# A change to a kernel

A Trainium2 kernel in raw Bass. Each change is traced through the code before it is run; then its result is given, and at the end why.

## The kernel

This version passes the check below. Parts that the changes do not touch are left out, as marked.

~~~python
from contextlib import ExitStack
import concourse.bass as bass
from concourse import mybir
F32 = mybir.dt.float32
I32 = mybir.dt.int32
ALU = mybir.AluOpType
ACT = mybir.ActivationFunctionType
AX = mybir.AxisListType
SCRATCH = 8704
P = 128
BANK = 512
EPS_LN = 1e-5
EPS_DENOM = 1e-6
FAR = 4096.0
def pipeline(eng, tiles, depth, step, peel=0):
    first = max(depth + depth % 2, peel)
    for t in range(first):
        step(t, t % 2, [k for k in range(depth) if k <= t])
    loops = (tiles - first) // 2
    with eng.Fori(0, loops) as i:
        for u in range(2):
            step(2 * i + (first + u), (first + u) % 2, list(range(depth)))
    for t in range(first + 2 * loops, tiles + depth - 1):
        step(t, t % 2, [k for k in range(depth) if t - k < tiles])
def wait(eng, sem, value):
    if isinstance(value, int) and value <= 0:
        return
    eng.wait_ge(sem, value)
def build(nc, x, ctxT, rows, cols, w0, wup, wdn, wq, keys, demb, uemb, wkv, wqc, woc,
          wgate, w1, w2, b1, b2, out):
    T, _, D = x.shape
    KC = D // P
    IC = wdn.shape[1]
    HID = IC * P
    HEADS, NK, TOP = 4, 64, 8
    NX = HID // NK
    PAIRS = TOP * TOP
    GRID = HID + PAIRS
    E = w1.shape[1]
    SLOTS = T + E - 1
    with ExitStack() as ctx:
        sorted_rows = nc.dram_tensor("sorted_rows", (SLOTS * P, D + 2), F32, kind="Internal").ap()
        def sb(name, shape, dt=F32):
            return ctx.enter_context(nc.sbuf_tensor(name, shape, dt))
        def sem(name):
            return ctx.enter_context(nc.semaphore(name))
        banks = [ctx.enter_context(nc.psum_tensor(f"bank{i}", [P, BANK], F32)) for i in (0, 1)]
        table_dots = ctx.enter_context(nc.psum_tensor("table_dots", [P, HID], F32))
        banks += [None, None]
        banks += [ctx.enter_context(nc.psum_tensor(f"bank{i}", [P, BANK], F32)) for i in (4, 5, 6, 7)]
        banks[2] = table_dots[:, 0:BANK]
        banks[3] = table_dots[:, BANK:HID]
        ROW = D + 2
        xs = sb("xs", [P, T, ROW])
        ctxb = sb("ctxb", [P, 2, KC, P])
        NR = rows.shape[1]
        rowb = sb("rowb", [P, NR])
        colb = sb("colb", [P, KC])
        gate = sb("gate", [P, 4])
        ident = sb("ident", [P, P])
        ones = sb("ones", [P, P])
        neg_half = sb("neg_half", [P, 1])
        wkvs = sb("wkvs", [P, KC, 2 * D])
        wqcs = sb("wqcs", [P, KC, D])
        wocs = sb("wocs", [P, KC, D])
        region1 = sb("region1", [P, E * KC * HID])
        region2 = sb("region2", [P, max(E * IC * D, 4 * HEADS * GRID)])
        region3 = sb("region3", [P, SCRATCH])
        def carve(region, at, *shape):
            n = 1
            for s in shape:
                n *= s
            names = " ".join("abcd"[:len(shape)])
            v = region[:, at:at + n]
            if len(shape) > 1:
                v = v.rearrange(f"p ({names}) -> p {names}", **dict(zip("abcd", shape)))
            return v, at + n
# ... lines 78 to 85 left out
        at2 = 0
        grid, at2 = carve(region2, at2, 2, HEADS, GRID)
        picked, at2 = carve(region2, at2, 2, HEADS, GRID)
        stats = sb("stats", [P, 2, 6])
        mv = sb("mv", [P, 2, 2])
        ve = sb("ve", [P, 2])
        rstd = sb("rstd", [P, 2])
        xn = sb("xn", [P, 2, D])
        xT = sb("xT", [P, 2, KC, P])
        at3 = 0
        w0s, at3 = carve(region3, at3, KC, D)
        tqs, at3 = carve(region3, at3, 2, KC, P)
        vws, at3 = carve(region3, at3, 2, D)
        prob, at3 = carve(region3, at3, 2, P)
        probT, at3 = carve(region3, at3, 2, P)
        u_buf, at3 = carve(region3, at3, 2, D)
        r_buf, at3 = carve(region3, at3, 2, D)
# ... lines 103 to 113 left out
        cand, _ = carve(region3, SCRATCH - 2 * HEADS * PAIRS, 2, HEADS, PAIRS)
# ... lines 115 to 123 left out
        at3 = 0
        kvb, at3 = carve(region3, at3, 2, 2 * D)
        kvs, at3 = carve(region3, at3, 2, KC, D)
        q1T, at3 = carve(region3, at3, 2, KC, P)
        aoTs, at3 = carve(region3, at3, 2, KC, P)
        audio, at3 = carve(region3, at3, 2, D)
        qb, at3 = carve(region3, at3, 2, D)
        kexp, at3 = carve(region3, at3, 2, D)
        krel, at3 = carve(region3, at3, 2, D)
        qexp, at3 = carve(region3, at3, 2, D)
        qrel, at3 = carve(region3, at3, 2, D)
        k1, at3 = carve(region3, at3, 2, D)
        q1, at3 = carve(region3, at3, 2, D)
        den, at3 = carve(region3, at3, 2, D)
        ao, at3 = carve(region3, at3, 2, D)
        res, at3 = carve(region3, at3, 2, D)
        assert at3 <= SCRATCH
        at3 = 0
        w1s = region1[:, :].rearrange("p (e k m) -> p e k m", e=E, k=KC)
        w2s = region2[:, 0:E * IC * D].rearrange("p (e m d) -> p e m d", e=E, m=IC)
        logits, at3 = carve(region3, at3, T, E)
        shifted, at3 = carve(region3, at3, T, E)
        onehot, at3 = carve(region3, at3, E, T)
        before, at3 = carve(region3, at3, E, T)
        places, at3 = carve(region3, at3, E, T)
        ranked, at3 = carve(region3, at3, T, E)
        fits, at3 = carve(region3, at3, E, T)
        slot_cmp, at3 = carve(region3, at3, SLOTS, E)
        top_logit, at3 = carve(region3, at3, T)
        exp_sum, at3 = carve(region3, at3, T)
        first_best, at3 = carve(region3, at3, T)
        place_f, at3 = carve(region3, at3, T)
        onehot_sum, at3 = carve(region3, at3, E)
        counts, at3 = carve(region3, at3, E)
        slots_of, at3 = carve(region3, at3, E)
        slot_end, at3 = carve(region3, at3, E)
        row_base, at3 = carve(region3, at3, E)
        slot_e, at3 = carve(region3, at3, SLOTS)
        b1s, at3 = carve(region3, at3, E, IC)
        b2s, at3 = carve(region3, at3, E * D)
        rows_in, at3 = carve(region3, at3, 2, ROW)
        h_pre, at3 = carve(region3, at3, HID)
        hTd, at3 = carve(region3, at3, 2, HID)
        rows_out, at3 = carve(region3, at3, 2, D)
        rows_late, at3 = carve(region3, at3, 2, ROW)
# ... lines 169 to 180 left out
        mv2 = sb("mv2", [P, 2, 2])
        ve2 = sb("ve2", [P, 2])
        rstd2 = sb("rstd2", [P, 2])
        col = 0
        def row(n):
            nonlocal col
            col += n
            return rowb[:, col - n:col]
        r_b0, r_bkv, r_bq, r_bo, r_gamma, r_beta = row(D), row(2 * D), row(D), row(D), row(D), row(D)
        r_bgate, r_gates = row(E), row(4)
        assert col == NR
        waits_taken = sem("waits_taken")
        def held(eng, s, value):
            if isinstance(value, int) and value <= 0:
                return
            eng.wait_ge(s, value)
            eng.sem_inc(waits_taken, 1)
        ld_x = [sem(f"ld_x{q}") for q in range(2)]
        ld_ca = [sem(f"ld_ca{q}") for q in range(2)]
        ld_cc = [sem(f"ld_cc{q}") for q in range(2)]
# ... lines 201 to 208 left out
        simw_mm = sem("simw_mm")
        simw_done = sem("simw_done")
        def sems(prefix, names):
            return {n: sem(f"{prefix}_{n}") for n in names.split()}
        a = sems("a", "ve rstd xn xT xTs tq tqs vw vws sc mx ex ri pt pts o u r x")
        b = sems("b", "ve rstd xn xT xTs sim simS mx cand ext t8 nm d8 e8 z rz grid dots "
                      "pick pickx ex zz act sum1 sum2 tail last st sts up act2 y x")
        c = sems("c", "ve rstd xn ab xT xTs kv kvb kex k1 kvm kvms ks q qb qex q1 qT qTs den dene deni "
                      "num ao aoT aoTs oo r ve2 rstd2 n ga be x")
# ... lines 218 to 226 left out
        def ln_stats(dve, src, q, n, v):
            dve.bn_stats(stats[:, q, :], src).then_inc(ln_bn, 1)
            held(dve, ln_bn, n + 1)
            dve.bn_aggr(mv[:, q, :], stats[:, q, :]).then_inc(ln_ag, 1)
            dve.wait_ge(ln_ag, n + 1)
            dve.tensor_scalar(ve[:, q:q + 1], mv[:, q, 1:2], EPS_LN, None, ALU.add).then_inc(v, 1)
        def ln_apply(dve, dst, src, q, s, rs, done):
            dve.wait_ge(rs, s + 1)
            dve.tensor_scalar(dst, src, mv[:, q, 0:1], rstd[:, q:q + 1], ALU.subtract, ALU.mult)\
               .then_inc(done, 1)
        def ln_rstd(pool, q, s, v, rs):
            pool.wait_ge(v, s + 1)
            pool.tensor_tensor(rstd[:, q:q + 1], ve[:, q:q + 1], neg_half[:, :], ALU.pow).then_inc(rs, 1)
        def tile_of(t):
            return bass.ds(t, 1)
        def loads(t, q):
            return 8 * (t - q) + 16
        def x_at(t):
            return xs[:, tile_of(t), 0:D].rearrange("p a d -> p (a d)")
# ... lines 246 to 252 left out
            def load_a(t, q, live):
                wait(sp, ln_bn, t - 1)
                sp.dma_start(x_at(t), x[tile_of(t)].rearrange("a p d -> (a p) d")).then_inc(ld_x[q], 16)
                wait(sp, a["vw"], t - 1)
                sp.dma_start(ctxb[:, q], ctxT[tile_of(t)].rearrange("a p k n -> (a p) k n")).then_inc(ld_ca[q], 16)
            pipeline(sp, T, 2, lambda t, q, live: load_a(t, q, live) if 0 in live else None)
            def load_c(t, q, live):
                if isinstance(t, int):
                    sp.wait_ge(a["vw"], T)
                wait(sp, c["kv"], t - 1)
                sp.dma_start(ctxb[:, q], ctxT[tile_of(t)].rearrange("a p k n -> (a p) k n")).then_inc(ld_cc[q], 16)
            pipeline(sp, T, 2, lambda t, q, live: load_c(t, q, live) if 0 in live else None)
            sp.wait_ge(d["scat"], 16 * T)
            def load_rows(t, q, live):
                if 0 in live:
                    wait(sp, f["xn"], t - 1)
                    sp.dma_start(rows_in[:, q], sorted_rows[bass.ds(t * P, P), :]).then_inc(ld_row[q], 16)
                if 1 in live:
                    s, r = t - 1, 1 - q
                    wait(sp, f["yo"], s - 1)
                    sp.dma_start(rows_late[:, r], sorted_rows[bass.ds(s * P, P), :]).then_inc(ld_late[r], 16)
            pipeline(sp, SLOTS, 2, load_rows, peel=4)
        @block.gpsimd
        def _(pool):
# ... lines 277 to 296 left out
            def step_a(t, q, live):
                if 0 in live:
                    ln_rstd(pool, q, t, a["ve"], a["rstd"])
            pipeline(pool, T, 5, step_a)
            def grids(t, q):
                pool.wait_ge(b["simS"], t + 1)
                wait(pool, b["ex"], HEADS * (t - 1))
                for h in range(HEADS):
                    pool.tensor_tensor(
                        grid[:, q, h, 0:HID].rearrange("p (a b) -> p a b", b=NK),
                        simS[:, q, h * NK:h * NK + NX].unsqueeze(2).to_broadcast([P, NX, NK]),
                        simS[:, q, BANK // 2 + h * NK:BANK // 2 + (h + 1) * NK].unsqueeze(1).to_broadcast([P, NX, NK]),
                        ALU.add).then_inc(b["grid"], 1)
            def sum_heads(s, q):
                for h in (0, 2):
                    pool.wait_ge(b["act"], HEADS * s + h + 2)
                    pool.tensor_tensor(picked[:, q, h], picked[:, q, h], picked[:, q, h + 1], ALU.add)\
                        .then_inc(b["sum1"], 1)
                pool.wait_ge(b["sum1"], 2 * s + 2)
                pool.tensor_tensor(picked[:, q, 0], picked[:, q, 0], picked[:, q, 2], ALU.add)\
                    .then_inc(b["sum2"], 1)
            def step_b(t, q, live):
                if 0 in live:
                    ln_rstd(pool, q, t, b["ve"], b["rstd"])
                if 2 in live:
                    sum_heads(t - 2, q)
                if 0 in live:
                    grids(t, q)
            pipeline(pool, T, 4, step_b)
            def step_c(t, q, live):
                if 0 in live:
                    ln_rstd(pool, q, t, c["ve"], c["rstd"])
                    pool.wait_ge(c["xn"], t + 1)
                    wait(pool, c["r"], t - 1)
                    pool.tensor_tensor(audio[:, q], xn[:, q], r_bo, ALU.add).then_inc(c["ab"], 1)
                if 2 in live:
                    pool.wait_ge(c["ve2"], t - 1)
                    pool.tensor_tensor(rstd2[:, q:q + 1], ve2[:, q:q + 1], neg_half[:, :], ALU.pow)\
                        .then_inc(c["rstd2"], 1)
            pipeline(pool, T, 3, step_c)
            def step_d(t, q, live):
                if 0 in live:
                    ln_rstd(pool, q, t, d["ve"], d["rstd"])
# ... lines 340 to 342 left out
            for t in range(T):
                pool.indirect_dma_start(out=sorted_rows, out_offset=bass.IndirectOffsetOnAxis(ap=place[:, t:t + 1], axis=0),
                                        in_=xs[:, t, :], in_offset=None).then_inc(d["scat"], 16)
            def step_f(t, q, live):
                if 0 in live:
                    ln_rstd(pool, q, t, f["ve"], f["rstd"])
                if 2 in live:
                    held(pool, f["yo"], t - 1)
                    pool.indirect_dma_start(
                        out=out.rearrange("t p d -> (t p) d"),
                        out_offset=bass.IndirectOffsetOnAxis(ap=token[:, q:q + 1], axis=0),
                        in_=rows_out[:, q], in_offset=None, bounds_check=T * P - 1, oob_is_err=False)\
                        .then_inc(sent[q], 16)
# ... lines 356 to 359 left out
        def _(dve):
            dve.wait_ge(consts, 4)
            def step_a(t, q, live):
# ... lines 363 to 385 left out
                if 4 in live:
                    dve.wait_ge(a["r"], s + 1)
                    dve.tensor_tensor(x_at(s), x_at(s), r_buf[:, q], ALU.add).then_inc(a["x"], 1)
                if 1 in live:
                    dve.wait_ge(a["xT"], t)
                    dve.tensor_copy(xT[:, 1 - q].rearrange("p k n -> p (k n)"), banks[0][:, 0:D]).then_inc(a["xTs"], 1)
            dve.wait_ge(ld_a, 64)
            dve.wait_ge(gates_done, 1)
            dve.wait_ge(d["iota"], 4)
# ... lines 395 to 405 left out
            def pick(s, r, h):
                if h == 0:
                    dve.wait_ge(b["dots"], s + 1)
                    wait(dve, b["st"], s - 1)
                dve.wait_ge(b["grid"], HEADS * s + h + 1)
                least = top[:, r, h, TOP - 1:TOP]
                dve.scalar_tensor_tensor(out=picked[:, r, h, 0:HID], in0=grid[:, r, h, 0:HID], scalar=least,
                                         in1=table_dots[:, :], op0=ALU.is_ge, op1=ALU.mult).then_inc(b["pick"], 1)
                dve.scalar_tensor_tensor(out=picked[:, r, h, HID:GRID], in0=grid[:, r, h, HID:GRID], scalar=least,
                                         in1=table_dots[:, HID - 1:HID].to_broadcast([P, PAIRS]),
                                         op0=ALU.is_ge, op1=ALU.mult).then_inc(b["pick"], 1)
            def weigh(s, r, h):
                dve.wait_ge(b["ex"], HEADS * s + h + 1)
                dve.tensor_tensor(picked[:, r, h], picked[:, r, h], grid[:, r, h], ALU.mult).then_inc(b["zz"], 1)
            def step_b(t, q, live):
# ... lines 421 to 442 left out
                    dve.tensor_copy(xT[:, q].rearrange("p k n -> p (k n)"), banks[0][:, 0:D]).then_inc(b["xTs"], 1)
# ... lines 444 to 459 left out
                    dve.tensor_copy(picked[:, q, 0, HID - 1:HID], tail[:, q:q + 1]).then_inc(b["last"], 1)
# ... lines 461 to 486 left out
                if F:
                    dve.wait_ge(b["t8"], t + 1)
                    dve.tensor_scalar(nm[:, q], top[:, q, :, 0], -1.0, None, ALU.mult).then_inc(b["nm"], 1)
                    wait(dve, b["e8"], t - 1)
                    dve.tensor_tensor(d8[:, q].rearrange("p (h k) -> p h k", k=TOP), top[:, q],
                                      top[:, q, :, 0:1].to_broadcast([P, HEADS, TOP]), ALU.subtract).then_inc(b["d8"], 1)
                if B1:
                    weigh(t - 1, 1 - q, 3)
            pipeline(dve, T, 4, step_b)
            def step_c(t, q, live):
                A0, A1, A2 = (k in live for k in range(3))
                if A0:
                    ln_stats(dve, x_at(t), q, t + 2 * T, c["ve"])
                if A1:
                    s, r = t - 1, 1 - q
                    dve.wait_ge(c["kex"], s + 1)
                    dve.scalar_tensor_tensor(out=k1[:, r], in0=kexp[:, r], scalar=1.0, in1=krel[:, r],
                                             op0=ALU.min, op1=ALU.add).then_inc(c["k1"], 1)
                    dve.wait_ge(c["qex"], s + 1)
                    dve.scalar_tensor_tensor(out=q1[:, r], in0=qexp[:, r], scalar=1.0, in1=qrel[:, r],
                                             op0=ALU.min, op1=ALU.add).then_inc(c["q1"], 1)
                if A2:
                    s = t - 2
                    dve.wait_ge(c["num"], s + 1)
                    dve.tensor_tensor(ao[:, q], banks[6][:, 0:D], den[:, q], ALU.mult).then_inc(c["ao"], 1)
                if A0:
                    ln_apply(dve, xn[:, q], x_at(t), q, t, c["rstd"], c["xn"])
                if A1:
                    s, r = t - 1, 1 - q
                    dve.wait_ge(c["q1"], s + 1)
                    dve.wait_ge(c["ks"], s + 1)
                    dve.tensor_tensor(den[:, r], q1[:, r], banks[3][:, 0:D], ALU.mult).then_inc(c["den"], 1)
                    dve.wait_ge(c["den"], s + 1)
                    dve.tensor_scalar(den[:, r], den[:, r], EPS_DENOM, None, ALU.add).then_inc(c["dene"], 1)
                    dve.wait_ge(c["dene"], s + 1)
                    dve.reciprocal(den[:, r], den[:, r]).then_inc(c["deni"], 1)
                if A0:
                    dve.wait_ge(c["xT"], t + 1)
                    dve.tensor_copy(xT[:, q].rearrange("p k n -> p (k n)"), banks[0][:, 0:D]).then_inc(c["xTs"], 1)
                if A2:
                    s = t - 2
                    dve.wait_ge(c["oo"], s + 1)
                    dve.wait_ge(c["ab"], s + 1)
                    dve.tensor_tensor(res[:, q], banks[7][:, 0:D], audio[:, q], ALU.add).then_inc(c["r"], 1)
                    dve.wait_ge(c["r"], s + 1)
                    dve.bn_stats(stats2[:, q, :], res[:, q]).then_inc(ln2_bn, 1)
                    held(dve, ln2_bn, s + 1)
                    dve.bn_aggr(mv2[:, q, :], stats2[:, q, :]).then_inc(ln2_ag, 1)
                    dve.wait_ge(ln2_ag, s + 1)
                    dve.tensor_scalar(ve2[:, q:q + 1], mv2[:, q, 1:2], EPS_LN, None, ALU.add).then_inc(c["ve2"], 1)
                if A0:
                    dve.wait_ge(c["kv"], t + 1)
                    wait(dve, c["kvm"], t - 1)
                    dve.tensor_tensor(kvb[:, q], banks[1][:], r_bkv, ALU.add).then_inc(c["kvb"], 1)
                    dve.wait_ge(c["q"], t + 1)
                    wait(dve, c["qex"], t - 1)
                    dve.tensor_tensor(qb[:, q], banks[4][:, 0:D], r_bq, ALU.add).then_inc(c["qb"], 1)
                if A2:
                    dve.wait_ge(c["rstd2"], s + 1)
                    dve.tensor_scalar(res[:, q], res[:, q], mv2[:, q, 0:1], rstd2[:, q:q + 1], ALU.subtract, ALU.mult)\
                       .then_inc(c["n"], 1)
                    dve.wait_ge(c["n"], s + 1)
                    dve.tensor_tensor(res[:, q], res[:, q], r_gamma, ALU.mult).then_inc(c["ga"], 1)
                    dve.wait_ge(c["ga"], s + 1)
                    dve.tensor_tensor(res[:, q], res[:, q], r_beta, ALU.add).then_inc(c["be"], 1)
                    dve.wait_ge(c["be"], s + 1)
                    dve.scalar_tensor_tensor(out=x_at(s), in0=res[:, q], scalar=gate[:, 1:2], in1=x_at(s),
                                             op0=ALU.mult, op1=ALU.add).then_inc(c["x"], 1)
            pipeline(dve, T, 3, step_c)
            def step_d(t, q, live):
                if 0 in live:
                    ln_stats(dve, x_at(t), q, t + 3 * T, d["ve"])
                if 1 in live:
                    s, r = t - 1, 1 - q
                    dve.wait_ge(d["xT"], s + 1)
                    dve.tensor_copy(xT[:, r].rearrange("p k n -> p (k n)"), banks[0][:, 0:D]).then_inc(d["xTs"], 1)
                if 0 in live:
                    ln_apply(dve, xn[:, q], x_at(t), q, t, d["rstd"], d["xn"])
                if 1 in live:
                    dve.wait_ge(d["lg"], s + 1)
                    dve.tensor_tensor(logits[:, tile_of(s), :].rearrange("p a e -> p (a e)"), banks[1][:, 0:E],
                                      r_bgate, ALU.add).then_inc(d["lgs"], 1)
            pipeline(dve, T, 2, step_d)
            links = [0]
            def link(ins):
                links[0] += 1
                ins.then_inc(routing, 1)
                dve.wait_ge(routing, links[0])
# ... lines 575 to 622 left out
                    dve.tensor_copy(xT[:, q].rearrange("p k n -> p (k n)"), banks[0][:, 0:D]).then_inc(f["xTs"], 1)
# ... lines 624 to 629 left out
        def _(act):
# ... lines 631 to 667 left out
            def step_b(t, q, live):
# ... lines 669 to 685 left out
                if B1:
# ... lines 687 to 693 left out
                    for h in range(HEADS):
                        act.wait_ge(b["zz"], HEADS * s + h + 1)
                        if h == 0:
                            act.wait_ge(b["rz"], s + 1)
# ... lines 698 to 702 left out
            def step_c(t, q, live):
                A0, A1, A2 = (k in live for k in range(3))
                if A2:
                    s = t - 2
                    act.wait_ge(c["aoT"], s + 1)
                    act.activation(aoTs[:, q].rearrange("p k n -> p (k n)"), banks[7][:, D:2 * D], ACT.Copy)\
                       .then_inc(c["aoTs"], 1)
                if A1:
                    s, r = t - 1, 1 - q
                    act.wait_ge(c["kvm"], s + 1)
                    wait(act, c["num"], s - 1)
                    act.activation(kvs[:, r].rearrange("p k n -> p (k n)"), banks[2], ACT.Copy).then_inc(c["kvms"], 1)
                    act.wait_ge(c["qT"], s + 1)
                    act.activation(q1T[:, r].rearrange("p k n -> p (k n)"), banks[5][:, 0:D], ACT.Copy)\
                       .then_inc(c["qTs"], 1)
                if A0:
                    act.wait_ge(c["kvb"], t + 1)
                    wait(act, c["k1"], t - 1)
                    act.activation(kexp[:, q], kvb[:, q, 0:D], ACT.Exp)
                    act.activation(krel[:, q], kvb[:, q, 0:D], ACT.Relu).then_inc(c["kex"], 1)
                    act.wait_ge(c["qb"], t + 1)
                    wait(act, c["q1"], t - 1)
                    act.activation(qexp[:, q], qb[:, q], ACT.Exp)
                    act.activation(qrel[:, q], qb[:, q], ACT.Relu).then_inc(c["qex"], 1)
# ... lines 727 to 729 left out
            pipeline(act, T, 3, step_c)
# ... lines 731 to 733 left out
            act.wait_ge(d["sh"], 1)
            act.activation(shifted, shifted, ACT.Exp).then_inc(d["ex"], 1)
            act.wait_ge(d["sei"], 1)
            act.wait_ge(d["ld_b"], 32)
            def step_f(t, q, live):
                if 1 in live:
# ... lines 740 to 742 left out
                    wait(act, f["hT"], 2 * s)
                    act.activation(h_pre, table_dots[:, :], ACT.Copy).then_inc(f["hs"], 1)
                    for g in range(2):
                        held(act, f["hT"], 2 * s + g + 1)
# ... lines 747 to 754 left out
        def _(pe):
            pe.wait_ge(consts, 4)
            pe.wait_ge(ld_a, 64)
            def transpose2(dst, src, done):
                for k in range(KC):
                    last = pe.transpose(dst[:, k * P:(k + 1) * P], src[:, k * P:(k + 1) * P], ident[:, :])
                last.then_inc(done, 1)
# ... lines 762 to 864 left out
            def step_c(t, q, live):
                A0, A1, A2 = (k in live for k in range(3))
                if A1:
                    s, r = t - 1, 1 - q
                    pe.wait_ge(c["k1"], s + 1)
                    wait(pe, c["kvms"], s)
                    for k in range(KC):
                        last = pe.matmul(banks[2][:, k * D:(k + 1) * D], k1[:, r, k * P:(k + 1) * P],
                                         kvb[:, r, D:2 * D], start=True, stop=True)
                    last.then_inc(c["kvm"], 1)
                    wait(pe, c["den"], s)
                    pe.matmul(banks[3][:, 0:D], ones[:, :], k1[:, r], start=True, stop=True).then_inc(c["ks"], 1)
                    pe.wait_ge(c["q1"], s + 1)
                    wait(pe, c["qTs"], s)
                    transpose2(banks[5], q1[:, r], c["qT"])
                if A0:
                    pe.wait_ge(c["xn"], t + 1)
                    wait(pe, c["xTs"], t)
                    transpose2(banks[0], xn[:, q], c["xT"])
                    pe.wait_ge(ld_cc[q], loads(t, q))
                    wait(pe, c["kvb"], t)
                    for k in range(KC):
                        last = pe.matmul(banks[1][:], ctxb[:, q, k], wkvs[:, k], start=(k == 0), stop=(k == KC - 1))
                    last.then_inc(c["kv"], 1)
                if A2:
                    s = t - 2
                    pe.wait_ge(c["ao"], s + 1)
                    wait(pe, c["r"], s)
                    transpose2(banks[7][:, D:2 * D], ao[:, q], c["aoT"])
                if A0:
                    pe.wait_ge(c["xTs"], t + 1)
                    wait(pe, c["qb"], t)
                    for k in range(KC):
                        last = pe.matmul(banks[4][:, 0:D], xT[:, q, k], wqcs[:, k], start=(k == 0), stop=(k == KC - 1))
                    last.then_inc(c["q"], 1)
                if A2:
                    pe.wait_ge(c["aoTs"], s + 1)
                    for k in range(KC):
                        last = pe.matmul(banks[7][:, 0:D], aoTs[:, q, k], wocs[:, k], start=(k == 0), stop=(k == KC - 1))
                    last.then_inc(c["oo"], 1)
                if A1:
                    s, r = t - 1, 1 - q
                    pe.wait_ge(c["kvms"], s + 1)
                    pe.wait_ge(c["qTs"], s + 1)
                    wait(pe, c["ao"], s)
                    for k in range(KC):
                        last = pe.matmul(banks[6][:, 0:D], q1T[:, r, k], kvs[:, r, k], start=(k == 0), stop=(k == KC - 1))
                    last.then_inc(c["num"], 1)
            pipeline(pe, T, 3, step_c)
            def step_d(t, q, live):
                if 0 in live:
                    pe.wait_ge(d["xn"], t + 1)
                    wait(pe, d["xTs"], t)
                    transpose2(banks[0], xn[:, q], d["xT"])
                if 1 in live:
                    s, r = t - 1, 1 - q
                    pe.wait_ge(d["xTs"], s + 1)
                    wait(pe, d["lgs"], s)
                    for k in range(KC):
                        last = pe.matmul(banks[1][:, 0:E], xT[:, r, k], wgates[:, k], start=(k == 0), stop=(k == KC - 1))
                    last.then_inc(d["lg"], 1)
            pipeline(pe, T, 2, step_d)
            pe.wait_ge(d["oh"], 1)
            pe.matmul(banks[5][:, 0:E], ones[:, :], onehot_sum, start=True, stop=True).then_inc(d["cnt"], 1)
            pe.matmul(banks[4][:, 0:T * E], below[:, :], onehot.rearrange("p e t -> p (e t)"), start=True, stop=False)
            pe.matmul(banks[4][:, 0:T * E], ones[:, :], before.rearrange("p e t -> p (e t)"), start=False, stop=True)\
# ... lines 931 to 975 left out
def kernel(**inputs):
# ... lines 977 to 980 left out
    def chunks(w):
        return w.reshape(-1, P, w.shape[-1]).transpose(1, 0, 2)
    x, context = v["x"], v["ctx_1024"]
    T, _, D = x.shape
    w1, w2 = v["L1_ffn_W1"], v["L1_ffn_W2"]
    E = w1.shape[0]
    keys = v["L0_ffn_keys"]
    arrays = {
        "x": x,
        "ctxT": context.transpose(0, 2, 1).reshape(T, -1, P, P).transpose(0, 2, 1, 3),
        "rows": np.concatenate([v[n].reshape(-1) for n in (
            "L0_xattn_b", "L1_xattn_bk", "L1_xattn_bv", "L1_xattn_bq", "L1_xattn_bo", "L1_xattn_gamma",
            "L1_xattn_beta", "L1_ffn_b_gate", "g_xattn", "g_ffn")])[None],
        "cols": v["L0_xattn_b"].reshape(-1, P).T,
# ... lines 995 to 1012 left out
    args = [nc.dram_tensor(n, a.shape, mybir.dt.from_np(a.dtype), kind="ExternalInput").ap()
            for n, a in arrays.items()]
    out = nc.dram_tensor("out", x.shape, F32, kind="ExternalOutput").ap()
# ... lines 1016 to 1019 left out
~~~

## The check

Each version is built for the chip and then run in the instruction-level simulator with its race detector on. The run must end, and the outputs must be finite and agree with the reference within bounds. A version can fail by a data race, a semaphore race, a deadlock, NaN or inf, wrong values, a read of memory that it has not written, or a refusal by the build. The simulator fills memory that was never written with NaN and refuses most reads of bytes that still belong to an earlier tile.

## Change 1, to the kernel above

~~~diff
--- before.py
+++ after.py
@@ -55,7 +55,7 @@
         ctxb = sb("ctxb", [P, 2, KC, P])
         NR = rows.shape[1]
         rowb = sb("rowb", [P, NR])
-        colb = sb("colb", [P, KC])
+        colb = sb("colb", [P, 2 * KC])
         gate = sb("gate", [P, 4])
         ident = sb("ident", [P, P])
         ones = sb("ones", [P, P])
@@ -122,22 +122,18 @@
         far, at = carve(region1, at, ROW)
         assert at <= E * KC * HID
         at3 = 0
-        kvb, at3 = carve(region3, at3, 2, 2 * D)
+        audio, at3 = carve(region3, at3, T, D)
+        v_c, at3 = carve(region3, at3, 2, D)
+        k1, at3 = carve(region3, at3, 2, D)
         kvs, at3 = carve(region3, at3, 2, KC, D)
         q1T, at3 = carve(region3, at3, 2, KC, P)
-        aoTs, at3 = carve(region3, at3, 2, KC, P)
-        audio, at3 = carve(region3, at3, 2, D)
-        qb, at3 = carve(region3, at3, 2, D)
-        kexp, at3 = carve(region3, at3, 2, D)
-        krel, at3 = carve(region3, at3, 2, D)
-        qexp, at3 = carve(region3, at3, 2, D)
-        qrel, at3 = carve(region3, at3, 2, D)
-        k1, at3 = carve(region3, at3, 2, D)
-        q1, at3 = carve(region3, at3, 2, D)
-        den, at3 = carve(region3, at3, 2, D)
-        ao, at3 = carve(region3, at3, 2, D)
+        den, at3 = carve(region3, at3, 2, KC, P)
         res, at3 = carve(region3, at3, 2, D)
         assert at3 <= SCRATCH
+        kexp, at2 = carve(region2, E * IC * D, 2, D)
+        qexp, at2 = carve(region2, at2, 2, KC, P)
+        assert at2 <= max(E * IC * D, 4 * HEADS * GRID)
+        ksum = sb("ksum", [P, 2, KC])
         at3 = 0
         w1s = region1[:, :].rearrange("p (e k m) -> p e k m", e=E, k=KC)
         w2s = region2[:, 0:E * IC * D].rearrange("p (e m d) -> p e m d", e=E, m=IC)
@@ -186,7 +182,7 @@
             nonlocal col
             col += n
             return rowb[:, col - n:col]
-        r_b0, r_bkv, r_bq, r_bo, r_gamma, r_beta = row(D), row(2 * D), row(D), row(D), row(D), row(D)
+        r_b0, r_bk, r_bv, r_bo, r_gamma, r_beta = (row(D) for _ in range(6))
         r_bgate, r_gates = row(E), row(4)
         assert col == NR
         waits_taken = sem("waits_taken")
@@ -206,6 +202,7 @@
         consts = sem("consts")
         ident_zero = sem("ident_zero")
         gates_done = sem("gates_done")
+        gated = sem("gated")
         simw_mm = sem("simw_mm")
         simw_done = sem("simw_done")
         def sems(prefix, names):
@@ -213,8 +210,8 @@
         a = sems("a", "ve rstd xn xT xTs tq tqs vw vws sc mx ex ri pt pts o u r x")
         b = sems("b", "ve rstd xn xT xTs sim simS mx cand ext t8 nm d8 e8 z rz grid dots "
                       "pick pickx ex zz act sum1 sum2 tail last st sts up act2 y x")
-        c = sems("c", "ve rstd xn ab xT xTs kv kvb kex k1 kvm kvms ks q qb qex q1 qT qTs den dene deni "
-                      "num ao aoT aoTs oo r ve2 rstd2 n ga be x")
+        c = sems("c", "ve rstd xn ab xT xTs kv vb kex k1 kvm kvms qT qex q1 den deni "
+                      "num ao oo r ve2 rstd2 n ga be x")
         d = sems("d", "ve rstd xn xT xTs lg lgs sh ex oh same cnt rank pli sei scat iota cvt fill ld_b "
                       "ld_w1 ld_w2")
         routing = sem("routing")
@@ -326,14 +323,24 @@
             def step_c(t, q, live):
                 if 0 in live:
                     ln_rstd(pool, q, t, c["ve"], c["rstd"])
-                    pool.wait_ge(c["xn"], t + 1)
-                    wait(pool, c["r"], t - 1)
-                    pool.tensor_tensor(audio[:, q], xn[:, q], r_bo, ALU.add).then_inc(c["ab"], 1)
-                if 2 in live:
-                    pool.wait_ge(c["ve2"], t - 1)
+                if 4 in live:
+                    pool.wait_ge(c["ve2"], t - 3)
                     pool.tensor_tensor(rstd2[:, q:q + 1], ve2[:, q:q + 1], neg_half[:, :], ALU.pow)\
                         .then_inc(c["rstd2"], 1)
-            pipeline(pool, T, 3, step_c)
+                if 5 in live:
+                    s, r = t - 5, 1 - q
+                    pool.wait_ge(c["n"], s + 1)
+                    pool.tensor_tensor(res[:, r], res[:, r], r_gamma, ALU.mult).then_inc(c["ga"], 1)
+                    pool.wait_ge(c["ga"], s + 1)
+                    pool.tensor_tensor(res[:, r], res[:, r], r_beta, ALU.add).then_inc(c["be"], 1)
+                    pool.wait_ge(c["be"], s + 1)
+                    pool.tensor_tensor(x_at(s), x_at(s), res[:, r], ALU.add).then_inc(c["x"], 1)
+                if 0 in live:
+                    pool.wait_ge(c["xn"], t + 1)
+                    pool.tensor_tensor(audio[:, tile_of(t)].rearrange("p a d -> p (a d)"), xn[:, q], r_bo, ALU.add)\
+                        .then_inc(c["ab"], 1)
+            pool.wait_ge(gated, 2)
+            pipeline(pool, T, 6, step_c)
             def step_d(t, q, live):
                 if 0 in live:
                     ln_rstd(pool, q, t, d["ve"], d["rstd"])
@@ -391,6 +398,8 @@
                     dve.tensor_copy(xT[:, 1 - q].rearrange("p k n -> p (k n)"), banks[0][:, 0:D]).then_inc(a["xTs"], 1)
             dve.wait_ge(ld_a, 64)
             dve.wait_ge(gates_done, 1)
+            for r in (r_gamma, r_beta):
+                dve.tensor_scalar(r, r, gate[:, 1:2], None, ALU.mult).then_inc(gated, 1)
             dve.wait_ge(d["iota"], 4)
             dve.memset(same_expert[:, :], 1.0).then_inc(d["same"], 1)
             dve.tensor_copy(down[:, :], ints[:, 0:E])
@@ -494,67 +503,68 @@
                     weigh(t - 1, 1 - q, 3)
             pipeline(dve, T, 4, step_b)
             def step_c(t, q, live):
-                A0, A1, A2 = (k in live for k in range(3))
-                if A0:
+                if 2 in live:
+                    s = t - 2
+                    dve.wait_ge(c["kex"], s + 1)
+                    dve.scalar_tensor_tensor(out=k1[:, q], in0=kexp[:, q], scalar=1.0, in1=k1[:, q],
+                                             op0=ALU.min, op1=ALU.add).then_inc(c["k1"], 1)
+                if 3 in live:
+                    s, r = t - 3, 1 - q
+                    dve.wait_ge(c["qex"], s + 1)
+                    dve.scalar_tensor_tensor(out=q1T[:, r], in0=qexp[:, r], scalar=1.0, in1=q1T[:, r],
+                                             op0=ALU.min, op1=ALU.add).then_inc(c["q1"], 1)
+                    dve.wait_ge(c["q1"], s + 1)
+                    dve.wait_ge(c["kvms"], s + 1)
+                    wait(dve, c["oo"], s - 1)
+                    for k in range(KC):
+                        dve.tensor_scalar(den[:, r, k], q1T[:, r, k], ksum[:, r, k:k + 1], EPS_DENOM,
+                                          ALU.mult, ALU.add).then_inc(c["den"], 1)
+                if 0 in live:
                     ln_stats(dve, x_at(t), q, t + 2 * T, c["ve"])
-                if A1:
-                    s, r = t - 1, 1 - q
-                    dve.wait_ge(c["kex"], s + 1)
-                    dve.scalar_tensor_tensor(out=k1[:, r], in0=kexp[:, r], scalar=1.0, in1=krel[:, r],
-                                             op0=ALU.min, op1=ALU.add).then_inc(c["k1"], 1)
-                    dve.wait_ge(c["qex"], s + 1)
-                    dve.scalar_tensor_tensor(out=q1[:, r], in0=qexp[:, r], scalar=1.0, in1=qrel[:, r],
-                                             op0=ALU.min, op1=ALU.add).then_inc(c["q1"], 1)
-                if A2:
-                    s = t - 2
-                    dve.wait_ge(c["num"], s + 1)
-                    dve.tensor_tensor(ao[:, q], banks[6][:, 0:D], den[:, q], ALU.mult).then_inc(c["ao"], 1)
-                if A0:
-                    ln_apply(dve, xn[:, q], x_at(t), q, t, c["rstd"], c["xn"])
-                if A1:
-                    s, r = t - 1, 1 - q
-                    dve.wait_ge(c["q1"], s + 1)
-                    dve.wait_ge(c["ks"], s + 1)
-                    dve.tensor_tensor(den[:, r], q1[:, r], banks[3][:, 0:D], ALU.mult).then_inc(c["den"], 1)
-                    dve.wait_ge(c["den"], s + 1)
-                    dve.tensor_scalar(den[:, r], den[:, r], EPS_DENOM, None, ALU.add).then_inc(c["dene"], 1)
-                    dve.wait_ge(c["dene"], s + 1)
+                if 3 in live:
+                    dve.wait_ge(c["den"], 2 * s + 2)
                     dve.reciprocal(den[:, r], den[:, r]).then_inc(c["deni"], 1)
-                if A0:
-                    dve.wait_ge(c["xT"], t + 1)
-                    dve.tensor_copy(xT[:, q].rearrange("p k n -> p (k n)"), banks[0][:, 0:D]).then_inc(c["xTs"], 1)
-                if A2:
-                    s = t - 2
+                if 5 in live:
+                    s, r = t - 5, 1 - q
+                    dve.wait_ge(c["rstd2"], s + 1)
+                    dve.tensor_scalar(res[:, r], res[:, r], mv2[:, r, 0:1], rstd2[:, r:r + 1], ALU.subtract, ALU.mult)\
+                       .then_inc(c["n"], 1)
+                if 4 in live:
+                    s = t - 4
                     dve.wait_ge(c["oo"], s + 1)
                     dve.wait_ge(c["ab"], s + 1)
-                    dve.tensor_tensor(res[:, q], banks[7][:, 0:D], audio[:, q], ALU.add).then_inc(c["r"], 1)
+                    wait(dve, c["x"], s - 1)
+                    dve.tensor_tensor(res[:, q], banks[7][:, 0:D], audio[:, tile_of(s)].rearrange("p a d -> p (a d)"),
+                                      ALU.add).then_inc(c["r"], 1)
+                if 0 in live:
+                    wait(dve, c["xT"], t - 1)
+                    wait(dve, c["ab"], t - 1)
+                    ln_apply(dve, xn[:, q], x_at(t), q, t, c["rstd"], c["xn"])
+                if 4 in live:
                     dve.wait_ge(c["r"], s + 1)
                     dve.bn_stats(stats2[:, q, :], res[:, q]).then_inc(ln2_bn, 1)
+                if 1 in live:
+                    s, r = t - 1, 1 - q
+                    dve.wait_ge(c["kv"], s + 1)
+                    wait(dve, c["kvm"], 2 * (s - 1))
+                    dve.tensor_tensor(v_c[:, r], banks[1][:, D:2 * D], r_bv, ALU.add).then_inc(c["vb"], 1)
+                if 4 in live:
+                    s = t - 4
                     held(dve, ln2_bn, s + 1)
                     dve.bn_aggr(mv2[:, q, :], stats2[:, q, :]).then_inc(ln2_ag, 1)
                     dve.wait_ge(ln2_ag, s + 1)
                     dve.tensor_scalar(ve2[:, q:q + 1], mv2[:, q, 1:2], EPS_LN, None, ALU.add).then_inc(c["ve2"], 1)
-                if A0:
-                    dve.wait_ge(c["kv"], t + 1)
-                    wait(dve, c["kvm"], t - 1)
-                    dve.tensor_tensor(kvb[:, q], banks[1][:], r_bkv, ALU.add).then_inc(c["kvb"], 1)
-                    dve.wait_ge(c["q"], t + 1)
-                    wait(dve, c["qex"], t - 1)
-                    dve.tensor_tensor(qb[:, q], banks[4][:, 0:D], r_bq, ALU.add).then_inc(c["qb"], 1)
-                if A2:
-                    dve.wait_ge(c["rstd2"], s + 1)
-                    dve.tensor_scalar(res[:, q], res[:, q], mv2[:, q, 0:1], rstd2[:, q:q + 1], ALU.subtract, ALU.mult)\
-                       .then_inc(c["n"], 1)
-                    dve.wait_ge(c["n"], s + 1)
-                    dve.tensor_tensor(res[:, q], res[:, q], r_gamma, ALU.mult).then_inc(c["ga"], 1)
-                    dve.wait_ge(c["ga"], s + 1)
-                    dve.tensor_tensor(res[:, q], res[:, q], r_beta, ALU.add).then_inc(c["be"], 1)
-                    dve.wait_ge(c["be"], s + 1)
-                    dve.scalar_tensor_tensor(out=x_at(s), in0=res[:, q], scalar=gate[:, 1:2], in1=x_at(s),
-                                             op0=ALU.mult, op1=ALU.add).then_inc(c["x"], 1)
-            pipeline(dve, T, 3, step_c)
+                if 3 in live:
+                    s, r = t - 3, 1 - q
+                    dve.wait_ge(c["deni"], s + 1)
+                    dve.wait_ge(c["num"], s + 1)
+                    dve.tensor_tensor(den[:, r].rearrange("p k n -> p (k n)"), banks[6][:, 0:D],
+                                      den[:, r].rearrange("p k n -> p (k n)"), ALU.mult).then_inc(c["ao"], 1)
+            pipeline(dve, T, 6, step_c)
             def step_d(t, q, live):
                 if 0 in live:
+                    if isinstance(t, int):
+                        dve.wait_ge(c["x"], T)
                     ln_stats(dve, x_at(t), q, t + 3 * T, d["ve"])
                 if 1 in live:
                     s, r = t - 1, 1 - q
@@ -701,33 +711,40 @@
             act.wait_ge(b["x"], T)
             act.wait_ge(d["fill"], 16 * SLOTS)
             def step_c(t, q, live):
-                A0, A1, A2 = (k in live for k in range(3))
-                if A2:
-                    s = t - 2
-                    act.wait_ge(c["aoT"], s + 1)
-                    act.activation(aoTs[:, q].rearrange("p k n -> p (k n)"), banks[7][:, D:2 * D], ACT.Copy)\
-                       .then_inc(c["aoTs"], 1)
-                if A1:
-                    s, r = t - 1, 1 - q
-                    act.wait_ge(c["kvm"], s + 1)
+                if 1 in live:
+                    s, r = t - 1, 1 - q
+                    act.wait_ge(c["xT"], s + 1)
+                    wait(act, c["qT"], s - 1)
+                    act.activation(xT[:, r].rearrange("p k n -> p (k n)"), banks[0][:, 0:D], ACT.Copy)\
+                       .then_inc(c["xTs"], 1)
+                if 2 in live:
+                    s = t - 2
+                    act.wait_ge(c["qT"], s + 1)
+                    wait(act, c["den"], 2 * (s - 1))
                     wait(act, c["num"], s - 1)
-                    act.activation(kvs[:, r].rearrange("p k n -> p (k n)"), banks[2], ACT.Copy).then_inc(c["kvms"], 1)
-                    act.wait_ge(c["qT"], s + 1)
-                    act.activation(q1T[:, r].rearrange("p k n -> p (k n)"), banks[5][:, 0:D], ACT.Copy)\
-                       .then_inc(c["qTs"], 1)
-                if A0:
-                    act.wait_ge(c["kvb"], t + 1)
-                    wait(act, c["k1"], t - 1)
-                    act.activation(kexp[:, q], kvb[:, q, 0:D], ACT.Exp)
-                    act.activation(krel[:, q], kvb[:, q, 0:D], ACT.Relu).then_inc(c["kex"], 1)
-                    act.wait_ge(c["qb"], t + 1)
-                    wait(act, c["q1"], t - 1)
-                    act.activation(qexp[:, q], qb[:, q], ACT.Exp)
-                    act.activation(qrel[:, q], qb[:, q], ACT.Relu).then_inc(c["qex"], 1)
+                    for k in range(KC):
+                        act.activation(qexp[:, q, k], banks[4][:, k * P:(k + 1) * P], ACT.Exp,
+                                       bias=colb[:, KC + k:KC + k + 1])
+                        last = act.activation(q1T[:, q, k], banks[4][:, k * P:(k + 1) * P], ACT.Relu,
+                                              bias=colb[:, KC + k:KC + k + 1])
+                    last.then_inc(c["qex"], 1)
+                if 1 in live:
+                    s, r = t - 1, 1 - q
+                    act.wait_ge(c["kv"], s + 1)
+                    wait(act, c["kvm"], 2 * (s - 1))
+                    act.activation(kexp[:, r], banks[1][:, 0:D], ACT.Exp)
+                    act.activation(k1[:, r], banks[1][:, 0:D], ACT.Relu).then_inc(c["kex"], 1)
+                if 2 in live:
+                    s = t - 2
+                    act.wait_ge(c["kvm"], 2 * s + 2)
+                    wait(act, c["num"], s - 1)
+                    wait(act, c["den"], 2 * (s - 1))
+                    act.activation(kvs[:, q].rearrange("p k n -> p (k n)"), banks[2], ACT.Copy)
+                    act.activation(ksum[:, q], banks[3][:, 0:KC], ACT.Copy).then_inc(c["kvms"], 1)
             for e in range(E):
                 act.dma_start(w1s[:, e], w1[:, e]).then_inc(d["ld_w1"], 16)
                 act.dma_start(w2s[:, e], w2[:, e]).then_inc(d["ld_w2"], 16)
-            pipeline(act, T, 3, step_c)
+            pipeline(act, T, 6, step_c)
             act.wait_ge(c["x"], T)
             act.dma_start(b1s, b1).then_inc(d["ld_b"], 16)
             act.dma_start(b2s[0:1], b2).then_inc(d["ld_b"], 16)
@@ -863,54 +880,63 @@
             pe.wait_ge(ld_cw, 48)
             pe.wait_ge(b["x"], T)
             def step_c(t, q, live):
-                A0, A1, A2 = (k in live for k in range(3))
-                if A1:
-                    s, r = t - 1, 1 - q
-                    pe.wait_ge(c["k1"], s + 1)
-                    wait(pe, c["kvms"], s)
-                    for k in range(KC):
-                        last = pe.matmul(banks[2][:, k * D:(k + 1) * D], k1[:, r, k * P:(k + 1) * P],
-                                         kvb[:, r, D:2 * D], start=True, stop=True)
-                    last.then_inc(c["kvm"], 1)
-                    wait(pe, c["den"], s)
-                    pe.matmul(banks[3][:, 0:D], ones[:, :], k1[:, r], start=True, stop=True).then_inc(c["ks"], 1)
-                    pe.wait_ge(c["q1"], s + 1)
-                    wait(pe, c["qTs"], s)
-                    transpose2(banks[5], q1[:, r], c["qT"])
-                if A0:
-                    pe.wait_ge(c["xn"], t + 1)
-                    wait(pe, c["xTs"], t)
-                    transpose2(banks[0], xn[:, q], c["xT"])
-                    pe.wait_ge(ld_cc[q], loads(t, q))
-                    wait(pe, c["kvb"], t)
-                    for k in range(KC):
-                        last = pe.matmul(banks[1][:], ctxb[:, q, k], wkvs[:, k], start=(k == 0), stop=(k == KC - 1))
-                    last.then_inc(c["kv"], 1)
-                if A2:
-                    s = t - 2
+                if 1 in live:
+                    s, r = t - 1, 1 - q
+                    pe.wait_ge(c["xn"], s + 1)
+                    wait(pe, c["xTs"], s)
+                    transpose2(banks[0], xn[:, r], c["xT"])
+                if 2 in live:
+                    s = t - 2
+                    pe.wait_ge(c["xTs"], s + 1)
+                    wait(pe, c["qex"], s)
+                    for o in range(KC):
+                        for k in range(KC):
+                            last = pe.matmul(banks[4][:, o * P:(o + 1) * P], wqcs[:, k, o * P:(o + 1) * P], xT[:, q, k],
+                                             start=(k == 0), stop=(k == KC - 1))
+                    last.then_inc(c["qT"], 1)
+                if 4 in live:
+                    s = t - 4
                     pe.wait_ge(c["ao"], s + 1)
                     wait(pe, c["r"], s)
-                    transpose2(banks[7][:, D:2 * D], ao[:, q], c["aoT"])
-                if A0:
-                    pe.wait_ge(c["xTs"], t + 1)
-                    wait(pe, c["qb"], t)
-                    for k in range(KC):
-                        last = pe.matmul(banks[4][:, 0:D], xT[:, q, k], wqcs[:, k], start=(k == 0), stop=(k == KC - 1))
-                    last.then_inc(c["q"], 1)
-                if A2:
-                    pe.wait_ge(c["aoTs"], s + 1)
-                    for k in range(KC):
-                        last = pe.matmul(banks[7][:, 0:D], aoTs[:, q, k], wocs[:, k], start=(k == 0), stop=(k == KC - 1))
+                    for k in range(KC):
+                        last = pe.matmul(banks[7][:, 0:D], den[:, q, k], wocs[:, k], start=(k == 0), stop=(k == KC - 1))
                     last.then_inc(c["oo"], 1)
-                if A1:
-                    s, r = t - 1, 1 - q
+                if 1 in live:
+                    s, r = t - 1, 1 - q
+                    pe.wait_ge(ld_cc[r], loads(s, r))
+                    wait(pe, c["kex"], s)
+                    wait(pe, c["vb"], s)
+                    pe.matmul(banks[1][:, 0:D], ones[0:1, :], r_bk[0:1], start=True, stop=False)
+                    for k in range(KC):
+                        pe.matmul(banks[1][:, 0:D], ctxb[:, r, k], wkvs[:, k, 0:D], start=False, stop=(k == KC - 1))
+                    for k in range(KC):
+                        last = pe.matmul(banks[1][:, D:2 * D], ctxb[:, r, k], wkvs[:, k, D:2 * D],
+                                         start=(k == 0), stop=(k == KC - 1))
+                    last.then_inc(c["kv"], 1)
+                if 2 in live:
+                    s = t - 2
+                    pe.wait_ge(c["k1"], s + 1)
+                    pe.wait_ge(c["vb"], s + 1)
+                    wait(pe, c["kvms"], s)
+                    for k in range(KC):
+                        last = pe.matmul(banks[2][:, k * D:(k + 1) * D], k1[:, q, k * P:(k + 1) * P],
+                                         v_c[:, q], start=True, stop=True)
+                    last.then_inc(c["kvm"], 1)
+                    for k in range(KC):
+                        last = pe.matmul(banks[3][:, k:k + 1], k1[:, q, k * P:(k + 1) * P], ones[:, 0:1],
+                                         start=True, stop=True)
+                    last.then_inc(c["kvm"], 1)
+                if 3 in live:
+                    s, r = t - 3, 1 - q
                     pe.wait_ge(c["kvms"], s + 1)
-                    pe.wait_ge(c["qTs"], s + 1)
+                    pe.wait_ge(c["q1"], s + 1)
                     wait(pe, c["ao"], s)
-                    for k in range(KC):
-                        last = pe.matmul(banks[6][:, 0:D], q1T[:, r, k], kvs[:, r, k], start=(k == 0), stop=(k == KC - 1))
+                    for o in range(KC):
+                        for k in range(KC):
+                            last = pe.matmul(banks[6][:, o * P:(o + 1) * P], kvs[:, r, k, o * P:(o + 1) * P], q1T[:, r, k],
+                                             start=(k == 0), stop=(k == KC - 1))
                     last.then_inc(c["num"], 1)
-            pipeline(pe, T, 3, step_c)
+            pipeline(pe, T, 6, step_c)
             def step_d(t, q, live):
                 if 0 in live:
                     pe.wait_ge(d["xn"], t + 1)
@@ -989,9 +1015,9 @@
         "x": x,
         "ctxT": context.transpose(0, 2, 1).reshape(T, -1, P, P).transpose(0, 2, 1, 3),
         "rows": np.concatenate([v[n].reshape(-1) for n in (
-            "L0_xattn_b", "L1_xattn_bk", "L1_xattn_bv", "L1_xattn_bq", "L1_xattn_bo", "L1_xattn_gamma",
+            "L0_xattn_b", "L1_xattn_bk", "L1_xattn_bv", "L1_xattn_bo", "L1_xattn_gamma",
             "L1_xattn_beta", "L1_ffn_b_gate", "g_xattn", "g_ffn")])[None],
-        "cols": v["L0_xattn_b"].reshape(-1, P).T,
+        "cols": np.concatenate([v["L0_xattn_b"], v["L1_xattn_bq"]]).reshape(-1, P).T,
         "w0": chunks(v["L0_xattn_W"].T),
         "wup": chunks(v["L0_ffn_W_up"].T),
         "wdn": chunks(v["L0_ffn_W_down"].T),
~~~

### Trace

1. The hunks, in order.
 - `colb` grows to `2 * KC` columns.
 - Region3 is recarved for step_c: `audio` (T, D), `v_c`, `k1`, `kvs`, `q1T`, `den`, `res`. `kexp` and `qexp` move to region2 from `E * IC * D`, and `ksum` is new.
 - `r_bq` leaves the rows. `gated` is new, and the c semaphores change.
 - Pool `step_c`: depth 6, gamma, beta and the x add.
 - DVE: gamma and beta are scaled by the gate, `step_c` is rewritten, and `step_d` waits for `c["x"]`.
 - ACT `step_c`: xT, qexp/q1T, kexp/k1, kvs/ksum.
 - PE `step_c`: q and the numerator computed transposed, banks 0, 1, 2, 3, 4, 6, 7.
 - Host: `rows` without bq, `cols` with bq.

2. Sizes. `banks[3] = table_dots[:, BANK:HID]` and the two-bank placement suggest HID = 1024. `kvb` filling one bank (2D = 512) gives D = 256, KC = 2, IC = 8, GRID = 1088. Region3 for step_c is 256T + 512 + 512 + 1024 + 512 + 512 + 512 = 256T + 3584 ≤ 8704, so T ≤ 20. T is not printed. The old carve was exactly 2·1024 + 13·512 = 8704. Region2 is at least 4·4·1088 = 17408; with E = 8, 16384 + 512 + 512 = 17408, which fits exactly. `rowb` loses 256 floats, more than `colb` (2) and `ksum` (4) add.

3. Does `rows` match? Six `row(D)` are b0, bk, bv, bo, gamma, beta, the host's order; then E and 4. `cols` reshapes 512 values to [4, 128].T, so bq sits in columns 2 and 3, which is `colb[:, KC + k]`. The `colb` load is left out; its source now has the same width.

4. Depth 6: `first` = 6, the same as the depth-5 `step_a` had (5 + 5 % 2). The loop starts at t = 6 and the tail runs to T + 4, with `t - k < tiles` guarding each stage.

5. Could the engines block each other? Take step 10.
 - DVE first needs `kex` of tile 8 (ACT step 9), then `qex` and `kvms` of tile 7 (ACT step 9), and `oo` count 6, tile 5 (PE step 9).
 - ACT step 9 needs xT of 8, qT of 7, kv of 8 and kvm of 7, all from PE step 9. PE step 9 needs k1 of 7 and q1 of 6, which DVE issues at the top of its step 9.
 - DVE then needs rstd of 10 (Pool step 10, first instruction), rstd2 of 5 (Pool step 9), oo of 6 (PE step 10), and `x` count 5, tile 4 (Pool step 9, stage 5, after `n` of 4 from DVE step 9).
 - PE step 10 needs ao of 6 (DVE step 9), xn of 9 (DVE step 9), kex and vb of 8, then k1 of 8 and q1 of 7 from the top of DVE step 10. DVE's last waits, kv of 9 and num of 7, come from PE step 10.
 
 Every edge points to an earlier step or an earlier place. At t = 0 only stage 0 runs. In the tail, t = T + 4 leaves stage 5 with n, ga, be, x. No cycle.

6. Is each double buffer free when rewritten? For tile s:
 - `v_c`, `k1`: `kvm` 2(s−1) covers both PE groups of tile s−2, since each tile increments twice. `kexp` was read by DVE before that k1.
 - `qexp`, `q1T`, `ksum`: `den` 2(s−1), two increments per tile. `q1T` and `kvs` also have `num` s−1.
 - `den`: `wait(dve, c["oo"], s - 1)`. `xT`: `qT` s−1. `xn`: `xT` and `ab` t−1. `res`: `x` s−1.
 - `rstd2[:, q]` of tile s needs `ve2` of s, which DVE issues after `n` of s−2. The strict FIFO and completion hold that, and `n` waited for the previous rstd2.
 - `ctxb`: SP waits for kv t−1.

7. Same-engine reads after writes: DVE waits for `q1`, `den` at 2s+2, `deni`, `r`, `ln2_bn` and `ln2_ag`. Pool waits `ga` and `be`. ACT carries its increment on the second of a pair, and the ScalarE queue is strict FIFO. Gamma scaling reads `gate[:, 1:2]` after `gates_done`, and Pool waits `gated` 2.

8. Arithmetic. q: lhsT `wqcs[:, k, o]` against xT gives [o, n], and the per-partition bias matches. The k bias enters through `ones[0:1, :]` times `r_bk[0:1]` with start=True, then start=False groups. ksum: k1ᵀ times a ones column gives the sum over n on d's partition, so `q1T * ksum + EPS_DENOM` equals the old denominator transposed. num: kvsᵀ·q1T is [o, n]. The quotient is directly the lhsT for `wocs`. x + res·(γg) + βg equals the old update.

9. Accumulation flags. In banks 4 and 6 the o = 0 chain is finished when o = 1 starts; bank 1's K half finishes before the V half starts. The Trainium skill's PSUM page says `first_mm` clears bits, not data, over the bank, so finished halves keep their values. Bank 3's two columns are single matmuls.

10. PSUM sharing between engines. PE rewrites bank 1 after `kex` and `vb`, bank 4 after `qex`, bank 0 after `xTs`, banks 2 and 3 after `kvms`, bank 6 after `ao`, bank 7 after `r`. But bank 1 has two readers: ACT `act.activation(kexp[:, r], banks[1][:, 0:D], ACT.Exp)` and DVE `dve.tensor_tensor(v_c[:, r], banks[1][:, D:2 * D], ...)`. Both wait only for `kv` s+1 and `kvm` 2(s−1). Is anything between them? No. The PSUM page counts read against read in one bank and quadrant as a collision on silicon. The bytes are disjoint and neither side writes, so it is no race over data; whether the check's detector reports two reads is not settled by any printed line. This stays as an open risk.

11. Phase borders. Audio is written at region3 offset 0 by Pool only after `c["xn"]`, which DVE issues after its whole step_b pipeline; ACT and PE wait for `b["x"]` T. The other step_b region3 users are partly left out. `kexp` overlays picked after `b["x"]`, and lies past the w2s DMA's end. At the far side, `dve.wait_ge(c["x"], T)` precedes d's LN and all logits writes; `c["x"]` T implies all audio, res, xn and xT reads are over. PE's d transpose into bank 0 follows its wait for `xTs` of T−1. b1s/b2s still wait for `c["x"]` T.

12. Operands: Pool's new ops touch SBUF only (res, r_gamma, r_beta, x). The DVE tensor ops have one PSUM input each. Matmuls write within one bank. K = 1 operands start at partition 0.

13. Weighing: no missing wait, no cycle, and algebra that agrees. The riskiest access is the paired read of bank 1. PE's next write is closed by `wait(pe, c["kex"], s)` and `wait(pe, c["vb"], s)`, leaving only read beside read. The forecast is a pass, with a bank-conflict report as the main alternative.

Verdict before the run: it passes the check (chance of passing: 71 in 100).

### Result

The version failed with a data race.

~~~text
PsumBankConflict: PSUM bank conflict (core 0): Activation READ(bank1) and the earlier DVE READ(bank1) both use PSUM bank 1, partitions 0-31, and nothing orders them: the earlier instruction is DVE instruction #963 and engine Activation is only synchronized with DVE instructions through #958.
Prior Instruction I-1476 : DVE TensorTensor wait:S[c_kv]>=1 out=[dt.float32@region3_set+4096:[[8704, 128], [1, 256]]] in=[dt.float32@bank1_set+256:[[512, 128], [1, 256]], dt.float32@rowb_set+512:[[1548, 128], [1, 256]]] op=AluOpType.add  update:S[c_vb]++1
Current Instruction I-2535 : ACT Activation wait:S[c_kv]>=1 out=[dt.float32@region2_set+16384:[[17408, 128], [1, 256]]] in=[dt.float32@bank1_set:[[512, 128], [1, 256]], 0, 1, 0] func=ActivationFunctionType.Exp 
~~~

## Trying a fix

Step 10 found this fault: DVE #963, the `v_c` add, and the ACT `Exp` into `kexp` both read bank 1 after only `c_kv` >= 1. One read must wait for the other; DVE can take `c["kex"]`, which covers ACT's `Exp` and `Relu`.

~~~diff
--- before.py
+++ after.py
@@ -548,4 +548,5 @@
                     dve.wait_ge(c["kv"], s + 1)
                     wait(dve, c["kvm"], 2 * (s - 1))
+                    dve.wait_ge(c["kex"], s + 1)
                     dve.tensor_tensor(v_c[:, r], banks[1][:, D:2 * D], r_bv, ALU.add).then_inc(c["vb"], 1)
                 if 4 in live:
~~~

DVE reads bank 1 only after both ACT reads of the tile. The next ACT read follows PE's refill, which waits for `vb`, so both directions are ordered. ACT reaches `kex` of tile t-1 needing only DVE work of step t-1 or earlier, so no cycle appears. The other banks in the printed step each have one reader engine. The remaining risk is a second fault hidden until now, likely at a phase border in left-out lines. Chance of passing: 85 in 100.

The patched version passed the check.

The run confirms that the added `dve.wait_ge(c["kex"], s + 1)` closes the conflict in the check, without deadlock and with outputs in bounds; the patched version was not run on a chip. The patch cures the fault: two engines' reads that share a bank and quadrant need one before the other. It gives up the overlap of DVE's V read with ACT's two reads of bank 1. Letting ACT wait for `c["vb"]` before its `Exp` is another place to mend.

## Why change 1 failed

The rule that decides the case is in the Trainium skill's PSUM page: two different engines on one bank and 32-partition quadrant collide, read against read included, disjoint columns included.

In the old `step_c` only DVE read bank 1 (`kvb[:, q], banks[1][:]`); ACT read SBUF `kvb` after `c["kvb"]`.

A run of the failing version on the chip can go wrong: the page measured `PSUM_COLLISION`, status 1004 and mostly wrong data for overlapping ScalarE and VectorE reads. Whether these two would overlap in time there is not run.

The trace in hindsight. Step 10 found the exact pair and cited the page's rule, then set it aside: "The bytes are disjoint and neither side writes, so it is no race over data", left as "an open risk". The page says disjoint columns and two reads still collide, so its own answer to "Is anything between them?" was enough to forecast the failure. Step 13 then said "no missing wait", which is false for this pair, and ranked the pass first.

Step 2's fit in region2 agrees with the message's 17408 and its `kexp` offset 16384.

To carry over. When a change leaves a PSUM bank with accesses from two different engines, check that something orders the two engines' accesses to that bank and quadrant, even when both only read and their columns are disjoint.
